# A change to a kernel

A Trainium2 kernel in Tile for eight cores. Each change is traced through the code before it is run; then its result is given, and at the end why.

## The reference

~~~python
import numpy as np
import jax
import jax.numpy as jnp
def _softmax(x, axis=-1):
    return jax.nn.softmax(x, axis=axis)
def _gelu(x):
    return jax.nn.gelu(x, approximate=True)
def _silu(x):
    return jax.nn.silu(x)
def _sigmoid(x):
    return jax.nn.sigmoid(x)
def _layernorm(x, axis=-1, eps=1e-05):
    m = jnp.mean(x, axis=axis, keepdims=True)
    v = jnp.var(x, axis=axis, keepdims=True)
    return (x - m) / jnp.sqrt(v + eps)
def _scatter_add(tgt, idx, src, axis=0):
    return tgt.at[idx].add(src)
def _segment_sum(src, seg, n):
    return jax.ops.segment_sum(src, seg, n)
kernel_name = 'mk_flamingo_gated_d1_seqx_r4_3b7e6b'
def setup_float32(seed: int=0):
    np.random.seed(seed)
    _w = jnp.asarray
    def _rec_inputs():
        import jax
        import jax.numpy as jnp
        _rk = jax.random.key(0)
        x = 7.22e-05 + 1 * jax.random.normal(jax.random.fold_in(_rk, 1), (32, 112, 256), jnp.float32)
        _lenS = 112 - jax.random.randint(jax.random.fold_in(_rk, 7), (32,), 0, max(1, 112 // 4) + 1, jnp.int32)
        _lenS2 = 375 - jax.random.randint(jax.random.fold_in(_rk, 8), (32,), 0, max(1, 375 // 4) + 1, jnp.int32)
        _ctx_1024P = jax.random.normal(jax.random.fold_in(_rk, 11), (32, 16, 256), jnp.float32)
        _ctx_1024c = jax.random.dirichlet(jax.random.fold_in(_rk, 511), 0.3 * jnp.ones((16,), jnp.float32), (32, 375))
        _ctx_1024t = jnp.einsum('bsk,bkd->bsd', _ctx_1024c, _ctx_1024P)
        _ctx_1024t = _ctx_1024t * jax.lax.rsqrt(jnp.mean(jnp.square(_ctx_1024t)) + 1e-12) * 0.953939
        ctx_1024 = 4.13588e-05 + 0.999923 * (_ctx_1024t + 0.3 * jax.random.normal(jax.random.fold_in(_rk, 611), (32, 375, 256), jnp.float32))
        _g = jax.random.normal(jax.random.fold_in(_rk, 9001), (2, 1), jnp.float32)
        _g = jnp.sign(_g) * jnp.maximum(jnp.abs(_g), 1.0) + (_g == 0) * 1.0
        g_xattn = _g[0]
        g_ffn = _g[1]
        return (x, ctx_1024, g_xattn, g_ffn)
    x, ctx_1024, g_xattn, g_ffn = _rec_inputs()
    def _L0_xattn_setup():
        import jax, jax.numpy as jnp
        import numpy as np
        EMB = 256
        HEADS = 16
        HEAD_DIM = EMB // HEADS
        key = jax.random.key(0)
        ks = jax.random.split(key, 11)
        B, S = (4, 512)
        scale = 1.0 / np.sqrt(EMB)
        inp = {'query': jax.random.normal(ks[0], (B, S, EMB), jnp.float32), 'key': jax.random.normal(ks[1], (B, S, EMB), jnp.float32), 'value': jax.random.normal(ks[2], (B, S, EMB), jnp.float32), 'Wq': jax.random.normal(ks[3], (EMB, EMB), jnp.float32) * scale, 'bq': jnp.zeros((EMB,), jnp.float32), 'Wk': jax.random.normal(ks[4], (EMB, EMB), jnp.float32) * scale, 'bk': jnp.zeros((EMB,), jnp.float32), 'Wv': jax.random.normal(ks[5], (EMB, EMB), jnp.float32) * scale, 'bv': jnp.zeros((EMB,), jnp.float32), 'Wo': jax.random.normal(ks[6], (EMB, EMB), jnp.float32) * scale, 'bo': jnp.zeros((EMB,), jnp.float32)}
        return inp
    _L0_xattn_all = _L0_xattn_setup()
    _L0_xattn_in = {k: v for k, v in _L0_xattn_all.items() if k in ('Wq', 'bq', 'Wk', 'bk', 'Wv', 'bv', 'Wo', 'bo')}
    del _L0_xattn_all
    def _L0_ffn_setup():
        import jax, jax.numpy as jnp
        import numpy as np
        B, S, D = (4, 512, 256)
        E, K = (8, 2)
        H = 352
        key = jax.random.key(0)
        kx, kr, k1, k2, k3 = jax.random.split(key, 5)
        s = 0.02
        return {'x': jax.random.normal(kx, (B, S, D), dtype=jnp.float32), 'w_router': jax.random.normal(kr, (E, D), dtype=jnp.float32) * s, 'w1': jax.random.normal(k1, (E, D, H), dtype=jnp.float32) * s, 'w2': jax.random.normal(k2, (E, H, D), dtype=jnp.float32) * s, 'w3': jax.random.normal(k3, (E, D, H), dtype=jnp.float32) * s}
    _L0_ffn_all = _L0_ffn_setup()
    _L0_ffn_in = {k: v for k, v in _L0_ffn_all.items() if k in ('w_router', 'w1', 'w2', 'w3')}
    del _L0_ffn_all
    return {'x': x, 'ctx_1024': ctx_1024, 'g_xattn': g_xattn, 'g_ffn': g_ffn, 'L0_xattn_Wq': _L0_xattn_in['Wq'], 'L0_xattn_bq': _L0_xattn_in['bq'], 'L0_xattn_Wk': _L0_xattn_in['Wk'], 'L0_xattn_bk': _L0_xattn_in['bk'], 'L0_xattn_Wv': _L0_xattn_in['Wv'], 'L0_xattn_bv': _L0_xattn_in['bv'], 'L0_xattn_Wo': _L0_xattn_in['Wo'], 'L0_xattn_bo': _L0_xattn_in['bo'], 'L0_ffn_w_router': _L0_ffn_in['w_router'], 'L0_ffn_w1': _L0_ffn_in['w1'], 'L0_ffn_w2': _L0_ffn_in['w2'], 'L0_ffn_w3': _L0_ffn_in['w3']}
def reference_float32(x, ctx_1024, g_xattn, g_ffn, L0_xattn_Wq, L0_xattn_bq, L0_xattn_Wk, L0_xattn_bk, L0_xattn_Wv, L0_xattn_bv, L0_xattn_Wo, L0_xattn_bo, L0_ffn_w_router, L0_ffn_w1, L0_ffn_w2, L0_ffn_w3):
    import jax
    import jax.numpy as jnp
    def _L0_xattn_ref(query, key, value, Wq, bq, Wk, bk, Wv, bv, Wo, bo):
        import jax, jax.numpy as jnp
        import numpy as np
        EMB = 256
        HEADS = 16
        HEAD_DIM = EMB // HEADS
        B, S, E = query.shape
        H, D = (HEADS, HEAD_DIM)
        def split_heads(x):
            return x.reshape(B, -1, H, D).transpose(0, 2, 1, 3)
        Q = split_heads(query @ Wq + bq)
        K = split_heads(key @ Wk + bk)
        V = split_heads(value @ Wv + bv)
        scores = jnp.einsum('bhqd,bhkd->bhqk', Q, K) / jnp.sqrt(jnp.float32(D))
        attn = jax.nn.softmax(scores, axis=-1)
        out = jnp.einsum('bhqk,bhkd->bhqd', attn, V)
        out = out.transpose(0, 2, 1, 3).reshape(B, S, E)
        return out @ Wo + bo
    def _L0_ffn_ref(x, w_router, w1, w2, w3):
        import jax, jax.numpy as jnp
        import numpy as np
        B, S, D = (4, 512, 256)
        E, K = (8, 2)
        H = 352
        bsz, seqlen, dim = x.shape
        xf = x.reshape(-1, dim)
        scores = jax.nn.softmax(xf @ w_router.T, axis=-1)
        expert_weights, expert_indices = jax.lax.top_k(scores, K)
        h = jax.nn.silu(jnp.einsum('td,edh->eth', xf, w1)) * jnp.einsum('td,edh->eth', xf, w3)
        y = jnp.einsum('eth,ehd->etd', h, w2)
        y_t = jnp.swapaxes(y, 0, 1)
        sel = jnp.take_along_axis(y_t, expert_indices[:, :, None], axis=1)
        out = jnp.sum(expert_weights[:, :, None] * sel, axis=1)
        return out.reshape(bsz, seqlen, dim)
    x = x + jnp.tanh(g_xattn[0]) * _L0_xattn_ref(_layernorm(x, axis=-1), ctx_1024, ctx_1024, L0_xattn_Wq, L0_xattn_bq, L0_xattn_Wk, L0_xattn_bk, L0_xattn_Wv, L0_xattn_bv, L0_xattn_Wo, L0_xattn_bo)
    x = x + jnp.tanh(g_ffn[0]) * _L0_ffn_ref(_layernorm(x, axis=-1), L0_ffn_w_router, L0_ffn_w1, L0_ffn_w2, L0_ffn_w3)
    return x
_drawn_inputs = setup_float32
def setup_float32(seed=0):
    import zlib
    import numpy as np
    out = dict(_drawn_inputs(seed))
    spreads = {'L0_xattn_bq': (0.0, 0.488),
     'L0_xattn_bk': (0.0, 0.8),
     'L0_xattn_bv': (0.0, 0.1),
     'L0_xattn_bo': (0.0, 0.1)}
    factors = {'L0_ffn_w_router': 8.0, 'L0_ffn_w1': 8.0, 'L0_ffn_w2': 8.0, 'L0_ffn_w3': 8.0}
    for name, (base, spread) in spreads.items():
        noise = np.random.default_rng([zlib.crc32(name.encode()), seed]).standard_normal(out[name].shape)
        drawn = base * np.exp(spread * noise) if base else spread * noise
        out[name] = jnp.asarray(drawn.astype(out[name].dtype))
    for name, factor in factors.items():
        out[name] = (out[name] * factor).astype(out[name].dtype)
    return out
def setup_inputs():
    return {k: jnp.asarray(v).astype(jnp.bfloat16) for k, v in setup_float32(0).items()}
def reference(**inputs):
    out = reference_float32(**{k: v.astype(jnp.float32) for k, v in inputs.items()})
    return jax.tree.map(lambda v: v.astype(jnp.bfloat16), out)
~~~

## The kernel

This version passes the check below.

~~~python
from concourse import bass, mybir
from concourse.kernels.custom_comms.operand import get_peer_info
from concourse.libnrt import PhysicalAddress, logical_to_physical_core_id
from concourse.bass_primitives import MemoryType
F32 = mybir.dt.float32
BF = mybir.dt.bfloat16
F16 = mybir.dt.float16
I32 = mybir.dt.int32
AF = mybir.ActivationFunctionType
OP = mybir.AluOpType
ET = mybir.EngineType
NB, T, D, KT, KP = 4, 112, 256, 3, 125
E, H = 8, 352
NC = E * H // 128
PLAN = """
LN3 V00 S000 CT10 O4 LN1 S001 CT11 O5 S010 LN2 S011 XN1 KP10 CT30 XN3 XN2 V01 S020 A00 QT1 CT20 S021 QP1 O6
QM11* CT21 QM10 A01 V02 V11* KP11* QT3 A02 QT2* S100 ON0 O7 QP2 S101 KP20 XB2 OT0 S110 S111 O8 QP3 QM21* QM20
XB0 S120 V10* QM31* S121 V12* KP21 S200 CT31 OP0 A10 S201 S210 KP30 A11 A12 XB1 S211 XA0* ON1 KP31 XT0 S220
OT1 QM30* S221 RO0 V20 SO0 OP1 V21 S300 GA0 S301 V22* A20 A21 SP0 S310 A22 XA1* S311 ON2 XT1 V30* S320 RO1 SO1
V31* S321 OT2 GA1 V32* A30 XB3 A31 CK0 SP1 OP2 A32 ON3 CK1 J0 XA2 C1 J2 I3 G0 G1 G2 J4 F0 OT3* XT2* F1 OP3 G3
RO2 XA3* G4 J5 SO2 J6 F2 GA2 J7 F3 XT3* F4 SP2 RO3 G5 SO3 G6 J8 GA3 G7 J9 F5 J10 F6 SP3 G8 J11 G9 G10 F7 J12
J13
"""
def input_shard_spec():
    c = ("core_a", "core_b", "hbm")
    return {"x": (c, None, None), "ctx_1024": (c, None, None)}
def kernel(tc, ins, outs):
    nc = tc.nc
    x, ctx, out = ins["x"], ins["ctx_1024"], outs[0]
    p = "L0_xattn_"
    with (
        tc.sbuf_pool(name="const", bufs=1) as cst,
        tc.sbuf_pool(name="big", bufs=1) as big,
        tc.sbuf_pool(name="work", bufs=NB) as wk,
        tc.sbuf_pool(name="small", bufs=4) as sw,
        tc.sbuf_pool(name="hidden", bufs=6) as hp,
        tc.sbuf_pool(name="fallback", bufs=1) as fb,
        tc.tile_pool(name="dram", bufs=1, space=MemoryType.DRAM) as dr,
        tc.psum_pool(name="psS", bufs=2) as psS,
        tc.psum_pool(name="psO", bufs=1) as psO,
        tc.psum_pool(name="psM", bufs=3) as psM,
        tc.manual_schedule(engines={ET.PE, ET.Activation, ET.DVE, ET.Pool, ET.SP}),
    ):
        x_sb = big.tile([T, NB, D], BF, name="x_sb")
        ctx_sb = [big.tile([KP, KT, D], BF, name=f"ctx_sb{b}") for b in range(NB)]
        W = {n: cst.tile([128, 2, D], BF, name=n) for n in ("Wk", "Wq", "Wv", "Wo")}
        rows = cst.tile([1, 3, D], BF, name="rows")
        grow = cst.tile([1, 2], BF, name="grow")
        wr_sb = cst.tile([E, D], BF, name="wr_sb")
        w1 = cst.tile([128, 2, E * H], BF, name="w1")
        w3 = cst.tile([128, 2, E * H], BF, name="w3")
        w2 = cst.tile([128, NC, D], BF, name="w2")
        def load_w(q, n):
            q.dma_start(out=W[n][:], in_=ins[p + n].rearrange("(k p) c -> p k c", p=128))
        def load_ctx(q, b):
            q.dma_start(out=ctx_sb[b][:], in_=ctx[b].rearrange("(p k) d -> p k d", k=KT))
        def load_row(q, dst, n):
            q.dma_start(out=dst, in_=ins[n].rearrange("(o c) -> o c", o=1))
        load_ctx(nc.sync, 0)
        nc.scalar.dma_start(out=x_sb[:, 0], in_=x[0])
        load_w(nc.sync, "Wk")
        load_row(nc.scalar, rows[:, 0], p + "bq")
        load_w(nc.scalar, "Wq")
        load_w(nc.sync, "Wv")
        nc.sync.dma_start(out=x_sb[:, 1:], in_=x[1:].rearrange("b t d -> t b d"))
        load_ctx(nc.sync, 1)
        load_row(nc.sync, grow[:, 0:1], "g_xattn")
        load_row(nc.sync, grow[:, 1:2], "g_ffn")
        load_row(nc.sync, rows[:, 1], p + "bv")
        load_row(nc.sync, rows[:, 2], p + "bo")
        load_w(nc.sync, "Wo")
        nc.sync.dma_start(out=wr_sb[:], in_=ins["L0_ffn_w_router"][:, :])
        load_ctx(nc.sync, 2)
        load_ctx(nc.sync, 3)
        for e0 in range(0, E, 2):
            es = slice(e0, e0 + 2)
            for w, n in ((w1, "L0_ffn_w1"), (w3, "L0_ffn_w3")):
                for k in range(2):
                    nc.sync.dma_start(out=w[:, k, e0 * H:(e0 + 2) * H].rearrange("p (e h) -> p e h", e=2),
                                      in_=ins[n][es, k * 128:(k + 1) * 128].rearrange("e p h -> p e h"))
            if e0 % 4 == 0:
                c0 = e0 // 4 * (NC // 2)
                nc.sync.dma_start(out=w2[:, c0:c0 + NC // 2],
                                  in_=ins["L0_ffn_w2"][e0:e0 + 4].rearrange("e h d -> (e h) d").rearrange("(c p) d -> p c d", p=128))
        idb = cst.tile([128, 128], BF, name="idb")
        nc.gpsimd.memset(idb[:], 0.0)
        nc.gpsimd.affine_select(out=idb[:], in_=idb[:], compare_op=OP.not_equal, fill=1.0, base=0,
                                pattern=[[-1, 128]], channel_multiplier=1)
        pi = cst.tile([128, 1], I32, name="pi")
        nc.gpsimd.iota(pi[:], pattern=[[0, 1]], base=0, channel_multiplier=1)
        onesb = cst.tile([1, 128], BF, name="onesb")
        nc.vector.memset(onesb[:], 1.0)
        onesh = cst.tile([1, T], F16, name="onesh")
        nc.vector.memset(onesh[:], 1.0)
        mhalf = cst.tile([T, NB], F32, name="mhalf")
        nc.vector.memset(mhalf[:], -0.5)
        zb = cst.tile([128, 128], BF, name="zb")
        nc.vector.memset(zb[:], 0.0)
        ebase = cst.tile([T, E], F32, name="ebase")
        nc.vector.memset(ebase[:], 2.718281828459045)
        warm = cst.tile([T, 2], F32, name="warm")
        nc.scalar.activation(warm[:], mhalf[:, :2], AF.Exp)
        ctxT = big.tile([128, 2, NB, KT, 128], BF, name="ctxT")
        nc.vector.memset(ctxT[:, :, :, :, KP:], 0.0)
        idh = cst.tile([128, 128], F16, name="idh")
        nc.vector.tensor_copy(idh[:], idb[:])
        nc.vector.tensor_scalar(pi[:], pi[:], 4, 7, OP.arith_shift_right, OP.bitwise_and)
        msk = cst.tile([128, 8], F32, name="msk")
        for v in range(8):
            nc.vector.tensor_scalar(msk[:, v:v + 1], pi[:], float(v), 0.25, OP.is_equal, OP.mult)
        mk8 = cst.tile([128, 8, T], F16, name="mk8")
        nc.vector.tensor_copy(mk8[:], msk[:].unsqueeze(2).broadcast_to([128, 8, T]))
        kT = big.tile([128, 2, NB, KT, 128], BF, name="kT")
        V = big.tile([128, NB, KT, 16, 17], BF, name="V")
        qm = big.tile([128, NB, 2, 8, T], F16, name="qm")
        P = [[big.tile([128, 16 * T + 16], BF, name=f"P{i}{k}") for k in range(KT)] for i in range(2)]
        ssum = big.tile([T, NB, 16], F32, name="ssum")
        bad = cst.tile([1, 1], I32, name="bad")
        onesc = cst.tile([T, 128], BF, name="onesc")
        nc.gpsimd.memset(onesc[:], 1.0)
        xfb = big.tile([T, NB, D], F16, name="xfb")
        gT = big.tile([E, NB, T], BF, name="gT")
        GB = big.tile([128, NB, E, T], BF, name="GB")
        gD = [dr.tile([E, T], BF, name=f"gD{b}") for b in range(NB)]
        xb = big.tile([T, NB, D], F32, name="xb")
        x1 = big.tile([T, NB, D], F32, name="x1")
        xfT = big.tile([128, 2, NB, T], F16, name="xfT")
        wrT = cst.tile([128, 2, E], BF, name="wrT")
        mine = [big.tile([T, D], BF, name=f"mine{b}") for b in range(NB)]
        cols = cst.tile([128, 2], F32, name="cols")
        tg = cst.tile([128, 2], F32, name="tg")
        live = {}
        def ln_stats(src, tag, first=False):
            st = wk.tile([T, 6], F32, name="st" + tag)
            mv = wk.tile([T, 2], F32, name="mv" + tag)
            nc.vector.bn_stats(st[:], src)
            nc.vector.bn_aggr(mv[:], st[:])
            rs = wk.tile([T, 1], F32, name="rs" + tag)
            (nc.vector if first else nc.gpsimd).tensor_scalar(rs[:], mv[:, 1:2], 1e-5, None, OP.add)
            nc.gpsimd.tensor_tensor(rs[:], rs[:], mhalf[:, :1], OP.pow)
            return mv, rs
        def ln_apply(eng, dst, src, mv, rs):
            eng.tensor_scalar(dst, src, mv[:, 0:1], rs[:, 0:1], OP.subtract, OP.mult)
        def q_ln(b):
            live["ln1", b] = ln_stats(x_sb[:, b], "a", first=b == 0)
        def q_apply(b):
            mv, rs = live["ln1", b]
            xn = wk.tile([T, D], F16, name="xn")
            ln_apply(nc.vector, xn[:], x_sb[:, b], mv, rs)
            live["xn", b] = xn
        def copy(dst, src, act):
            if act:
                nc.scalar.activation(dst, src, AF.Copy)
            else:
                nc.vector.tensor_copy(dst, src)
        def q_tr(b, act=False):
            xp = psM.tile([128, 2, T], F16, name="m")
            for k in range(2):
                nc.tensor.transpose(xp[:, k], live["xn", b][:, k * 128:(k + 1) * 128], idh[:T, :T])
            xnT = wk.tile([128, 2, T], F16, name="xnT")
            copy(xnT[:], xp[:], act)
            live["xnT", b] = xnT
        def q_mask(b, g, eng):
            eng.tensor_tensor(qm[:, b, g], live["q", b][:, g].unsqueeze(1).broadcast_to([128, 8, T]), mk8[:], OP.mult)
        def q_proj(b, gs, act=False):
            qp = psM.tile([128, 2, T], F32, name="m")
            q = wk.tile([128, 2, T], F16, name="q")
            live["q", b] = q
            for g in gs:
                for k in range(2):
                    nc.tensor.matmul(qp[:, g], lhsT=W["Wq"][:, k, g * 128:(g + 1) * 128], rhs=live["xnT", b][:, k],
                                     start=k == 0 and g == gs[0], stop=k == 1, skip_group_check=True)
            for g in gs:
                if act:
                    nc.scalar.activation(q[:, g], qp[:, g], AF.Identity, bias=cols[:, g:g + 1])
                else:
                    nc.vector.tensor_scalar(q[:, g], qp[:, g], cols[:, g:g + 1], None, OP.add)
            if b == 0:
                for g in gs:
                    for r in range(2):
                        rr = slice(r * 4, r * 4 + 4)
                        nc.vector.tensor_tensor(qm[:, b, g, rr], q[:, g].unsqueeze(1).broadcast_to([128, 4, T]), mk8[:, rr], OP.mult)
        def ctx_tr(b, k, act=False):
            cp = psM.tile([128, KT, 128], BF, name="m")
            for t in range(KT):
                nc.tensor.transpose(cp[:, t, :KP], ctx_sb[b][:, t, k * 128:(k + 1) * 128], idb[:KP, :KP])
            copy(ctxT[:, k, b, :, :KP], cp[:, :, :KP], act)
        def k_proj(b, g, act=False):
            kp = psM.tile([128, KT, 128], F32, name="m")
            for k in range(2):
                nc.tensor.matmul(kp[:], lhsT=W["Wk"][:, k, g * 128:(g + 1) * 128], rhs=ctxT[:, k, b], start=k == 0, stop=k == 1)
            copy(kT[:, g, b], kp[:], act)
        def v_proj(b, t, act=True):
            vp = psM.tile([128, 16, 16], F32, name="m")
            for k in range(2):
                nc.tensor.matmul(vp[:], lhsT=ctxT[:, k, b, t], rhs=W["Wv"][:, k], start=k == 0, stop=k == 1)
            copy(V[:, b, t, :, :16], vp[:], act)
        def scores(b, t, g):
            s = psS.tile([128, 2, 512], F32, name="s")
            for r in range(2):
                nc.tensor.matmul(s[:, r, :4 * T], lhsT=kT[:, g, b, t], rhs=qm[:, b, g, r * 4:r * 4 + 4], start=True, stop=True)
            nc.scalar.activation(
                P[b % 2][t][:, g * 8 * T:(g + 1) * 8 * T].rearrange("p (r c) -> p r c", r=2),
                s[:, :, :4 * T], AF.Exp)
        def av(b, t):
            if t == 0:
                live["o", b] = psO.tile([128, 16, 17], F32, name="o")
            o = live["o", b]
            for h in range(16):
                nc.tensor.matmul(o[:, h], lhsT=P[b % 2][t][:KP, h * T:h * T + 128], rhs=V[:KP, b, t, h],
                                 start=(t == 0 and h == 0), stop=t == KT - 1, skip_group_check=True)
        def normalize(b):
            o = live["o", b]
            rs = sw.tile([T, 16, 1], F32, name="rs")
            nc.vector.tensor_copy(ssum[:, b], o[:T, :, 16])
            nc.vector.reciprocal(rs[:], ssum[:, b].unsqueeze(2))
            on = wk.tile([T, 16, 16], F16, name="on")
            nc.vector.tensor_tensor(on[:], o[:T, :, :16], rs[:].broadcast_to([T, 16, 16]), OP.mult)
            live["on", b] = on
        def o_tr(b, act=False):
            onf = live["on", b][:].rearrange("p h d -> p (h d)")
            op = psM.tile([128, 2, T], F16, name="m")
            for k in range(2):
                nc.tensor.transpose(op[:, k], onf[:, k * 128:(k + 1) * 128], idh[:T, :T])
            oT = wk.tile([128, 2, T], F16, name="oT")
            copy(oT[:], op[:], act)
            live["oT", b] = oT
        def o_proj(b):
            oT = live["oT", b]
            ap = psM.tile([T, D], F32, name="m")
            for k in range(2):
                nc.tensor.matmul(ap[:], lhsT=oT[:, k], rhs=W["Wo"][:, k], start=k == 0, stop=k == 1)
            nc.vector.scalar_tensor_tensor(x1[:, b], ap[:], tg[:T, 0:1], xb[:, b], OP.mult, OP.add)
            live["ln2", b] = ln_stats(x1[:, b], "b")
        def xf_apply(b, eng):
            ln_apply(eng, xfb[:, b], x1[:, b], *live["ln2", b])
        def xf_tr(b, act=False):
            fp = psM.tile([128, 2, T], F16, name="m")
            for k in range(2):
                nc.tensor.transpose(fp[:, k], xfb[:, b, k * 128:(k + 1) * 128], idh[:T, :T])
            copy(xfT[:, :, b], fp[:], act)
        def router(b):
            lp = psM.tile([T, E], F32, name="m")
            for k in range(2):
                nc.tensor.matmul(lp[:], lhsT=xfT[:, k, b], rhs=wrT[:, k], start=k == 0, stop=k == 1)
            l = sw.tile([T, E], F32, name="l")
            nc.vector.tensor_copy(l[:], lp[:])
            m8 = sw.tile([T, 8], F32, name="m8")
            nc.vector.max(m8[:], l[:])
            ex = sw.tile([T, E], F32, name="ex")
            nc.vector.tensor_scalar(ex[:], l[:], m8[:, 0:1], None, OP.subtract)
            sm = sw.tile([T, 1], F32, name="sm")
            live["r", b] = l, m8, ex, sm
        def soft(b):
            _, _, ex, sm = live["r", b]
            if b < 2:
                nc.scalar.activation(ex[:], ex[:], AF.Exp, accum_out=sm[:])
            else:
                nc.gpsimd.tensor_tensor(ex[:], ebase[:], ex[:], OP.pow)
        def gates(b):
            l, m8, ex, sm = live["r", b]
            if b > 1:
                nc.vector.reduce_sum(sm[:], ex[:], axis=mybir.AxisListType.X)
            nc.vector.reciprocal(sm[:], sm[:])
            nc.vector.scalar_tensor_tensor(ex[:], l[:], m8[:, 1:2], ex[:], OP.is_ge, OP.mult)
            g = sw.tile([T, E], BF, name="g")
            nc.vector.tensor_scalar(g[:], ex[:], sm[:], tg[:T, 1:2], OP.mult, OP.mult)
            live["g", b] = g
        def spread(b):
            gp = psM.tile([E, T], BF, name="m")
            nc.tensor.transpose(gp[:], live["g", b][:], idb[:T, :T])
            nc.vector.tensor_copy(gT[:, b], gp[:])
            nc.sync.dma_start(out=gD[b][:], in_=gT[:, b])
            nc.sync.dma_start(out=GB[:, b], in_=gD[b][:].unsqueeze(0).broadcast_to([128, E, T]))
        def check_sums(b0, b1):
            n = (b1 - b0) * 16
            src = ssum[:, b0:b1].rearrange("p b h -> p (b h)")
            cl = sw.tile([T, n], F32, name=f"cl{b0}")
            nc.vector.tensor_scalar(cl[:], src, 1e25, 1e-15, OP.min, OP.max)
            nc.vector.tensor_tensor(live["off"][:, b0 * 16:b1 * 16], cl[:], src, OP.not_equal)
        def check_count():
            cp = psM.tile([1, NB * 16], F32, name="m")
            nc.tensor.matmul(cp[:], lhsT=onesc[:, :1], rhs=live["off"][:], start=True, stop=True)
            nc.vector.reduce_max(bad[:], cp[:], axis=mybir.AxisListType.X)
        def check_load():
            live["bad"] = nc.values_load(bad[:], min_val=0, max_val=128)
        def exact_attention():
            on = live["on", NB - 1]
            onf = on[:].rearrange("p h d -> p (h d)")
            with tc.For_i(0, NB, 1) as b:
                with tc.For_i(0, 2, 1) as g:
                    kc = fb.tile([128, 1, 1, KT, KP], BF, name="kc")
                    nc.vector.tensor_copy(kc[:], kT[:, bass.ds(g, 1), bass.ds(b, 1), :, :KP])
                    with tc.For_i(0, 8, 1) as v:
                        qc = fb.tile([128, 1, 1, 1, T], F16, name="qc")
                        nc.vector.tensor_copy(qc[:], qm[:, bass.ds(b, 1), bass.ds(g, 1), bass.ds(v, 1)])
                        h = g * 8 + v
                        vh = fb.tile([KP, 1, KT, 1, 17], BF, name="vh")
                        nc.vector.tensor_copy(vh[:], V[:KP, bass.ds(b, 1), :, bass.ds(h, 1)])
                        sp = psM.tile([T, KT, KP], F32, name="m")
                        nc.tensor.matmul(sp[:], lhsT=qc[:, 0, 0, 0], rhs=kc[:, 0, 0], start=True, stop=True)
                        mx = fb.tile([T, 1], F32, name="mx")
                        nc.vector.reduce_max(mx[:], sp[:].rearrange("p k c -> p (k c)"), axis=mybir.AxisListType.X)
                        nc.vector.tensor_scalar(mx[:], mx[:], -1.0, None, OP.mult)
                        pe = fb.tile([T, KT, KP], BF, name="pe")
                        nc.scalar.activation(pe[:], sp[:], AF.Exp, bias=mx[:])
                        tp = psM.tile([KP, KT, 128], BF, name="m")
                        for t in range(KT):
                            nc.tensor.transpose(tp[:, t, :T], pe[:, t], idb[:T, :T])
                        pT = fb.tile([KP, KT, T], BF, name="pT")
                        nc.vector.tensor_copy(pT[:], tp[:, :, :T])
                        op = psM.tile([T, 17], F32, name="m")
                        for t in range(KT):
                            nc.tensor.matmul(op[:], lhsT=pT[:, t], rhs=vh[:, 0, t, 0], start=t == 0, stop=t == KT - 1)
                        rc = fb.tile([T, 1], F32, name="rc")
                        nc.vector.reciprocal(rc[:], op[:, 16:17])
                        nc.vector.tensor_scalar(on[:, bass.ds(h, 1)], op[:, :16].unsqueeze(1), rc[:], None, OP.mult)
                op = psM.tile([128, 2, T], F16, name="m")
                for k in range(2):
                    nc.tensor.transpose(op[:, k], onf[:, k * 128:(k + 1) * 128], idh[:T, :T])
                oT = fb.tile([128, 2, T], F16, name="oT")
                nc.vector.tensor_copy(oT[:], op[:])
                ap = psM.tile([T, D], F32, name="m")
                for k in range(2):
                    nc.tensor.matmul(ap[:], lhsT=oT[:, k], rhs=W["Wo"][:, k], start=k == 0, stop=k == 1)
                xr = fb.tile([T, 1, D], F32, name="xr")
                nc.vector.scalar_tensor_tensor(xr[:, 0], ap[:], tg[:T, 0:1], xb[:, bass.ds(b, 1)][:, 0], OP.mult, OP.add)
                nc.vector.tensor_copy(x1[:, bass.ds(b, 1)], xr[:])
                st = fb.tile([T, 6], F32, name="st")
                mv = fb.tile([T, 2], F32, name="mv")
                nc.vector.bn_stats(st[:], xr[:, 0])
                nc.vector.bn_aggr(mv[:], st[:])
                rs = fb.tile([T, 1], F32, name="rs")
                nc.gpsimd.tensor_scalar(rs[:], mv[:, 1:2], 1e-5, None, OP.add)
                nc.gpsimd.tensor_tensor(rs[:], rs[:], mhalf[:, :1], OP.pow)
                xf = fb.tile([T, 1, D], F16, name="xf")
                ln_apply(nc.vector, xf[:, 0], xr[:, 0], mv, rs)
                nc.vector.tensor_copy(xfb[:, bass.ds(b, 1)], xf[:])
                fp = psM.tile([128, 2, T], F16, name="m")
                for k in range(2):
                    nc.tensor.transpose(fp[:, k], xf[:, 0, k * 128:(k + 1) * 128], idh[:T, :T])
                fT = fb.tile([128, 2, 1, T], F16, name="fT")
                nc.vector.tensor_copy(fT[:, :, 0], fp[:])
                nc.vector.tensor_copy(xfT[:, :, bass.ds(b, 1)], fT[:])
                lp = psM.tile([T, E], F32, name="m")
                for k in range(2):
                    nc.tensor.matmul(lp[:], lhsT=fT[:, k, 0], rhs=wrT[:, k], start=k == 0, stop=k == 1)
                l = fb.tile([T, E], F32, name="l")
                nc.vector.tensor_copy(l[:], lp[:])
                m8 = fb.tile([T, 8], F32, name="m8")
                nc.vector.max(m8[:], l[:])
                ex = fb.tile([T, E], F32, name="ex")
                nc.vector.tensor_scalar(ex[:], l[:], m8[:, 0:1], None, OP.subtract)
                nc.gpsimd.tensor_tensor(ex[:], ebase[:], ex[:], OP.pow)
                sm = fb.tile([T, 1], F32, name="sm")
                nc.vector.reduce_sum(sm[:], ex[:], axis=mybir.AxisListType.X)
                nc.vector.reciprocal(sm[:], sm[:])
                nc.vector.scalar_tensor_tensor(ex[:], l[:], m8[:, 1:2], ex[:], OP.is_ge, OP.mult)
                ge = fb.tile([T, E], F32, name="ge")
                nc.vector.tensor_scalar(ge[:], ex[:], sm[:], tg[:T, 1:2], OP.mult, OP.mult)
                gd = fb.tile([T, E, T], BF, name="gd")
                nc.vector.tensor_tensor(gd[:], idb[:T, :T].unsqueeze(1).broadcast_to([T, E, T]),
                                        ge[:].unsqueeze(2).broadcast_to([T, E, T]), OP.mult)
                for i in range(2):
                    gp = psM.tile([128, 1, E // 2, T], F32, name="m")
                    nc.tensor.matmul(gp[:, 0], lhsT=onesc[:], rhs=gd[:, i * 4:i * 4 + 4], start=True, stop=True)
                    nc.vector.tensor_copy(GB[:, bass.ds(b, 1), i * 4:i * 4 + 4], gp[:])
        wp = psS.tile([128, 2, 512], F32, name="s")
        def keep_warm(n):
            for _ in range(n):
                nc.tensor.matmul(wp[:, 0, :128], lhsT=zb[:], rhs=zb[:], start=True, stop=True)
        keep_warm(24)
        q_ln(0)
        for i in range(2):
            for k in range(KT):
                nc.gpsimd.memset(P[i][k][:, 16 * T:], 0.0)
        nc.gpsimd.memset(V[:, :, :, :, 16:17], 1.0)
        ctx_tr(0, 0)
        ctx_tr(0, 1, act=True)
        q_apply(0)
        cp = psO.tile([128, 2], F32, name="o")
        for i in range(2):
            nc.tensor.matmul(cp[:, i:i + 1], lhsT=rows[:, 0, i * 128:(i + 1) * 128], rhs=onesb[:, :1],
                             start=i == 0, stop=True, skip_group_check=True)
        nc.vector.tensor_copy(cols[:], cp[:])
        keep_warm(7)
        q_tr(0)
        k_proj(0, 0, act=True)
        q_proj(0, (0,), act=False)
        k_proj(0, 1, act=True)
        q_proj(0, (1,), act=False)
        def once(i):
            if i == 4:
                gp = psM.tile([128, 2], F32, name="m")
                nc.tensor.matmul(gp[:], lhsT=onesb[:], rhs=grow[:], start=True, stop=True)
                nc.scalar.activation(tg[:], gp[:], AF.Tanh)
            elif i == 5:
                bvc = psM.tile([128, 2], F32, name="m")
                for k in range(2):
                    nc.tensor.matmul(bvc[:, k:k + 1], lhsT=rows[:, 1, k * 128:(k + 1) * 128], rhs=onesb[:, :1],
                                     start=k == 0, stop=True, skip_group_check=True)
                bvs = cst.tile([128, 2], BF, name="bvs")
                nc.vector.tensor_copy(bvs[:], bvc[:])
                live["bvs"] = bvs
            elif i == 6:
                bvs = live["bvs"]
                bp = psM.tile([1, D], F32, name="m")
                for k in range(2):
                    nc.tensor.matmul(bp[:], lhsT=bvs[:, k:k + 1], rhs=W["Wo"][:, k], start=k == 0, stop=k == 1)
                brow = cst.tile([1, D], F16, name="brow")
                nc.vector.tensor_tensor(brow[:], bp[:], rows[:, 2], OP.add)
                live["brow"] = brow
            elif i == 7:
                bb = psM.tile([T, D], F32, name="m")
                nc.tensor.matmul(bb[:], lhsT=onesh[:], rhs=live["brow"][:], start=True, stop=True)
                bbs = cst.tile([T, D], F32, name="bbs")
                nc.vector.tensor_scalar(bbs[:], bb[:], tg[:T, 0:1], None, OP.mult)
                live["bbs"] = bbs
            elif i == 8:
                wrp = psM.tile([128, 2, E], BF, name="m")
                for k in range(2):
                    nc.tensor.transpose(wrp[:, k], wr_sb[:, k * 128:(k + 1) * 128], idb[:E, :E])
                nc.vector.tensor_copy(wrT[:], wrp[:])
        def up(ps, w, c, rhs, start):
            for k in range(2):
                nc.tensor.matmul(ps, lhsT=w[:, k, c * 128:(c + 1) * 128], rhs=rhs[:, k], start=start and k == 0, stop=k == 1, skip_group_check=True)
        def pair_mm(c, bs, s):
            n = len(bs) * T
            rhs = xfT[:, :, bs[0]:bs[0] + len(bs)]
            for i, ps in enumerate(s):
                up(ps[:, :n], w1, c + i, rhs, True)
                up(ps[:, n:2 * n], w3, c + i, rhs, False)
        def banks():
            s = psS.tile([128, 2, 512], F32, name="s")
            return s, [s[:, 0], s[:, 1]]
        def pair_act(s):
            n = 2 * T
            sl = sw.tile([128, 2, n], BF, name="sla")
            h3 = sw.tile([128, 2, n], BF, name="h3")
            hs = hp.tile([128, 2, n], BF, name="hsa")
            nc.scalar.activation(sl[:], s[:, :, :n], AF.Silu)
            nc.scalar.activation(h3[:], s[:, :, n:2 * n], AF.Copy)
            nc.vector.tensor_tensor(hs[:], h3[:], sl[:], OP.mult)
            return hs
        def width(c):
            return 4 if c == NC - 6 else 2
        GL = big.tile([128, 2, 6, T], BF, name="GL")
        def last_gates():
            for b in (2, 3):
                for i in range(6):
                    for lo, hi, e in owners(NC - 6 + i):
                        nc.gpsimd.tensor_copy(GL[lo:hi, b - 2, i], GB[lo:hi, b, e])
        def single(c, b):
            n = width(c) * T
            i0 = c - NC + 6
            s = psS.tile([128, 2, 512], F32, name="s")
            q = (psO if i0 == 0 else psM).tile([128, n], F32, name="o" if i0 == 0 else "m")
            for ps, w in ((s[:, 0], w1), (q, w3)):
                for m in range(width(c)):
                    up(ps[:, m * T:(m + 1) * T], w, c + m, xfT[:, :, b], m == 0)
            sl = sw.tile([128, n], BF, name=f"slb{n}")
            hs = hp.tile([128, n // T, T], BF, name=f"hsb{n}")
            flat = hs[:].rearrange("p m t -> p (m t)")
            nc.scalar.activation(sl[:], s[:, 0, :n], AF.Silu)
            nc.vector.tensor_tensor(flat, q[:], GL[:, b - 2, i0:i0 + width(c)].rearrange("p m t -> p (m t)"), OP.mult)
            nc.vector.tensor_tensor(flat, flat, sl[:], OP.mult)
            return hs
        def owners(c):
            got = []
            for q in range(4):
                e = (c * 128 + q * 32) // H
                if got and got[-1][2] == e and got[-1][0] in (0, 64):
                    got[-1][1] = q * 32 + 32
                else:
                    got.append([q * 32, q * 32 + 32, e])
            return got
        def gating(job, hs):
            c, bs = job
            b0, nb = (bs, 1) if isinstance(bs, int) else (bs[0], len(bs))
            if nb == 1:
                return
            todo = {}
            for i in range(2):
                for lo, hi, e in owners(c + i):
                    todo.setdefault((lo, hi), []).append((i, e))
            if len(todo) > 1:
                todo = {}
                cuts = sorted({v for i in range(2) for lo, hi, _ in owners(c + i) for v in (lo, hi)})
                for lo, hi in zip(cuts, cuts[1:]):
                    todo[lo, hi] = [(i, ((c + i) * 128 + lo) // H) for i in range(2)]
            for (lo, hi), parts in todo.items():
                while parts:
                    i, e = parts[0]
                    m = 1
                    while m < len(parts) and parts[m] == (i + m, e):
                        m += 1
                    pr = slice(lo, hi)
                    dst = hs[pr, i:i + m].rearrange("p m (b t) -> p m b t", b=nb)
                    g = GB[pr, b0:b0 + nb, e].unsqueeze(1).broadcast_to([hi - lo, m, nb, T])
                    nc.vector.tensor_tensor(dst, dst, g, OP.mult)
                    parts = parts[m:]
        def down(y, c, lhs, first, last):
            nc.tensor.matmul(y, lhsT=lhs, rhs=w2[:, c], start=first, stop=last, skip_group_check=True)
        jobs = [(c, [0, 1]) for c in range(0, NC, 2)] + [(c, [2, 3]) for c in range(0, NC - 6, 2)]
        jobs += [(c, b) for b in (2, 3) for c in (NC - 6, NC - 2)]
        done = []
        y = {}
        def flush(j):
            c, bs = jobs[j]
            hs = done[j]
            if j == 0:
                yy = psO.tile([T, 2, D], F32, name="o")
                y[0], y[1] = yy[:, 0], yy[:, 1]
            elif c == 0:
                y[2], y[3] = [psM.tile([T, D], F32, name="m")[:] for _ in range(2)]
            if isinstance(bs, int):
                for i in range(width(c)):
                    down(y[bs], c + i, hs[:, i], False, c + i == NC - 1)
            else:
                for i in range(2):
                    for k, b in enumerate(bs):
                        down(y[b], c + i, hs[:, i, k * T:(k + 1) * T], c + i == 0 and b != 1, c + i == NC - 1)
            if c + (width(c) if isinstance(bs, int) else 2) == NC:
                for b in ([bs] if isinstance(bs, int) else bs):
                    nc.vector.tensor_tensor(mine[b][:], y[b], x1[:, b], OP.add)
        def pair_again(j):
            for i in range(2):
                s = psM.tile([128, 512], F32, name="m")
                pair_mm(jobs[j][0] + i, jobs[j][1], [s])
                sl = fb.tile([128, 2 * T], BF, name="sla")
                nc.scalar.activation(sl[:], s[:, :2 * T], AF.Silu)
                nc.vector.tensor_tensor(done[j][:, i], s[:, 2 * T:4 * T], sl[:], OP.mult)
        gated = set()
        def job(i, count=False):
            a, bs = jobs[i]
            if isinstance(bs, int):
                done.append(single(a, bs))
            else:
                s, halves = banks()
                pair_mm(a, bs, halves)
                if count:
                    check_count()
                done.append(pair_act(s))
        def checked_job(i):
            a, bs = jobs[i]
            check_load()
            s, halves = banks()
            pair_mm(a, bs, halves)
            with tc.If(live["bad"] != 0, preferred_fallthrough_block=False):
                exact_attention()
                for k in range(i):
                    pair_again(k)
                    if k in gated:
                        gating(jobs[k], done[k])
                pair_mm(a, bs, halves)
            done.append(pair_act(s))
        def gate(i):
            if i not in gated:
                gated.add(i)
                gating(jobs[i], done[i])
        live["off"] = sw.tile([T, NB * 16], BF, name="off")
        pool, vec = nc.gpsimd, nc.vector
        step = {
            "S": lambda a, v: scores(*a),
            "V": lambda a, v: v_proj(*a, act=not v),
            "A": lambda a, v: av(*a),
            "ON": lambda a, v: normalize(*a),
            "CT": lambda a, v: ctx_tr(*a, act=v),
            "LN": lambda a, v: q_ln(*a),
            "XN": lambda a, v: q_apply(*a),
            "QT": lambda a, v: q_tr(*a, act=v),
            "QP": lambda a, v: q_proj(*a, (0, 1)),
            "QM": lambda a, v: q_mask(*a, pool if v else vec),
            "KP": lambda a, v: k_proj(*a, act=v),
            "OT": lambda a, v: o_tr(*a, act=v),
            "OP": lambda a, v: o_proj(*a),
            "XB": lambda a, v: pool.tensor_tensor(xb[:, a[0]], live["bbs"][:], x_sb[:, a[0]], OP.add),
            "XA": lambda a, v: xf_apply(*a, vec if v else pool),
            "XT": lambda a, v: xf_tr(*a, act=v),
            "RO": lambda a, v: router(*a),
            "SO": lambda a, v: soft(*a),
            "GA": lambda a, v: gates(*a),
            "SP": lambda a, v: spread(*a),
            "O": lambda a, v: once(*a),
            "CK": lambda a, v: check_sums(*((0, 3) if a[0] == 0 else (3, 4))),
            "J": lambda a, v: job(*a),
            "C": lambda a, v: job(*a, count=True),
            "I": lambda a, v: checked_job(*a),
            "G": lambda a, v: gate(*a),
            "F": lambda a, v: flush(*a),
        }
        flushed = 0
        for word in PLAN.split():
            name = word.rstrip("*").rstrip("0123456789")
            digits = word[len(name):].rstrip("*")
            step[name]([int(digits)] if name in "CIJGF" else [int(d) for d in digits], word.endswith("*"))
            flushed += name == "F"
        last_gates()
        n = len(jobs)
        for i in range(len(done), n - 4):
            while len(gated) < i - 1:
                gate(len(gated))
            job(i)
            while flushed < i - 2:
                flush(flushed)
                flushed += 1
        def flush_to(i):
            nonlocal flushed
            while flushed <= i:
                gate(flushed)
                flush(flushed)
                flushed += 1
        gate(n - 6)
        for i, f in ((n - 4, n - 6), (n - 3, n - 5), (n - 2, n - 3), (n - 1, n - 1)):
            gate(min(i - 1, n - 5))
            job(i)
            flush_to(f)
        every = [big.tile([T, 8, D], BF, name=f"every{b}") for b in range(NB)]
        o = out.rearrange("(r b) t d -> b t r d", r=8)
        with tc.collective(replica_groups=[list(range(8))], shared_outs=[t[:] for t in every], sems=NB) as cc:
            for arm in tc.SwitchCoreId([ET.Pool, ET.SP]):
                rank = arm.logical % 8
                base = arm.logical - rank
                def address(r):
                    return PhysicalAddress.from_phys(logical_to_physical_core_id(base + r, arm.node_id_4), arm.pa.node_id)
                if rank:
                    peer = get_peer_info(arm.pa, address(0))
                    for b in range(NB):
                        cc.remote_dma(every[b][:, rank], mine[b][:], remote_sem=cc.sems[b], pid=peer.peer_pid,
                                      routing_id=peer.peer_routing_id, dma_engine_mask=peer.peer_dma_mask)
                else:
                    cc.wait_entry_barrier(synchronizes=[t[:] for t in every])
                    total = sum(bin(get_peer_info(address(r), arm.pa).peer_dma_mask).count("1") for r in range(1, 8))
                    for b in range(NB):
                        cc.wait_inc(cc.sems[b], total, acquire=[every[b][:]])
                        nc.sync.dma_start(out=o[b, :, 0], in_=mine[b][:])
                        nc.sync.dma_start(out=o[b, :, 1:], in_=every[b][:, 1:])
~~~

## The check

Each version is built for the chip and then run in the instruction-level simulator with its race detector on. The run must end, and the outputs must be finite and agree with the reference within bounds. A version can fail by a data race, a semaphore race, a deadlock, NaN or inf, wrong values, a read of memory that it has not written, or a refusal by the build. The simulator fills memory that was never written with NaN and refuses most reads of bytes that still belong to an earlier tile. Tile gives a tile its slot at its first write; tiles of one tag take their slots in the order in which the code first writes them, while other ready work may be reordered; a deadlock over slots is found when the kernel is built.

## Change 1, to the kernel above

~~~diff
--- before.py
+++ after.py
@@ -17,7 +17,7 @@
 QM11* CT21 QM10 A01 V02 V11* KP11* QT3 A02 QT2* S100 ON0 O7 QP2 S101 KP20 XB2 OT0 S110 S111 O8 QP3 QM21* QM20
 XB0 S120 V10* QM31* S121 V12* KP21 S200 CT31 OP0 A10 S201 S210 KP30 A11 A12 XB1 S211 XA0* ON1 KP31 XT0 S220
 OT1 QM30* S221 RO0 V20 SO0 OP1 V21 S300 GA0 S301 V22* A20 A21 SP0 S310 A22 XA1* S311 ON2 XT1 V30* S320 RO1 SO1
-V31* S321 OT2 GA1 V32* A30 XB3 A31 CK0 SP1 OP2 A32 ON3 CK1 J0 XA2 C1 J2 I3 G0 G1 G2 J4 F0 OT3* XT2* F1 OP3 G3
+V31* S321 OT2 GA1 V32* A30 XB3 A31 CK0 SP1 OP2 A32 ON3 CK1 J0 XA2 J2 C1 I3 G0 G1 G2 J4 OT3* F0 XT2* F1 OP3 G3
 RO2 XA3* G4 J5 SO2 J6 F2 GA2 J7 F3 XT3* F4 SP2 RO3 G5 SO3 G6 J8 GA3 G7 J9 F5 J10 F6 SP3 G8 J11 G9 G10 F7 J12
 J13
 """
~~~

### Trace

1. The diff changes one line of `PLAN`, in two places.
 - Hunk part a: `C1 J2 I3` becomes `J2 C1 I3`. It touches the psS tag "s", the psM tile "m" of `check_count`, the tags `sla`, `h3` and `hsa`, and the list `done`.
 - Hunk part b: `F0 OT3*` becomes `OT3* F0`. It touches the psO tag "o" (`yy`), one psM slot for `op`, and the PE order.

2. Part a, the count. `check_count` reads `live["off"]` and writes `bad`. `CK0` and `CK1` still precede `J0`, so both halves of `off` (columns 0..47 and 48..63) are written. `C1` still precedes `I3`, whose `check_load` reads `bad`. On DVE, `reduce_max` now follows the multiply of the J2 word, and its source `cp` comes from a PE matmul issued after job 1's matmuls. No cycle: the multiply waits only on Activation, which waits only on the earlier matmuls. This closes.

3. Part a, slots. Tag "s" has two slots, used in turn by J0, J2, C1 and I3. Each is freed by the two activations of its own `pair_act`, issued before the next tile of that slot. `hsa` has six slots. J0, J2, C1, I3, J4 and J5 fill them, and the seventh first write, J6, comes after `F0` and `F1`, as before. This closes as to space and deadlock.

4. Part a, indices. Does `done` keep its meaning? `job(i)` takes `a, bs = jobs[i]` but ends in `done.append(pair_act(s))`; it never writes at index i. By hand:
 - J0: `jobs[0] = (0, [0, 1])`, and `done[0]` holds chunks 0 and 1.
 - J2: `jobs[2] = (4, [0, 1])`, and `len(done)` is 1, so `done[1]` holds chunks 4 and 5.
 - C1: `jobs[1] = (2, [0, 1])`, so `done[2]` holds chunks 2 and 3.
 - I3: `done[3]` holds chunks 6 and 7, as it should. J4 and all later words append at their own number, up to the last.
 So entries 1 and 2 are exchanged.

5. The readers. `G1` runs `gating(jobs[1], done[1])`, with c = 2: chunk 2 (rows 256..383) takes the gates of experts 0 and 1, split at row 352, or partition 96. Chunk 3 takes expert 1. The data are hidden rows 512..767, which belong to expert 1 up to row 703 and to expert 2 after it. `F1` calls `flush(1)`, where `down(y[b], c + i, hs[:, i, ...])` multiplies by `w2[:, 2]` and `w2[:, 3]`. Hidden rows 512..767 therefore meet the output weights of rows 256..511. `G2` and `F2` make the opposite error. Shapes match, so no builder rule or simulator guard speaks.

6. Could the fallback mend it? In `checked_job(3)`, `pair_again(k)` writes `done[k]` from `jobs[k][0]`, which would put the right chunks into entries 1 and 2. It runs only under `tc.If(live["bad"] != 0, ...)`. `bad` is nonzero only if a softmax sum leaves 1e-15..1e25. Normalized queries, weights of scale 1/16, the 0.25 mask and biases of spread 0.488 and 0.8 give scores of order one and sums of order some hundreds. The branch is not taken on these inputs, so the exchange stands.

7. Size. 512 of 2816 hidden rows are misused, for batches 0 and 1 of every core. The FFN weights have spread 0.16, so with 256 normalized inputs the two projections have spread about 2.6, and an expert's output is of several units. Tokens routed to experts 0, 1 or 2 get wrong terms of that order, scaled by gate and `tanh(g_ffn)` of at least 0.76. Rounding cannot hide that.

8. Part b. `OT3*` reads `live["on", 3]`, written by `ON3` (and by the fallback before it), and takes a psM slot that its Activation copy frees. `F0` needs the psO slot of `o` for batch 3, whose readers are the DVE instructions of `ON3`, long before. `F0` also needs `G0`, which still precedes it. `oT` is read by `OP3`, after both. PE program order merely puts two transposes before four down matmuls. This closes.

9. Weighing: no race, slot cycle or unwritten read arises. The exchange in `done` is certain on every schedule with `bad` zero, and gives finite but wrong rows for batches 0 and 1. The forecast is wrong values.

Verdict before the run: it gives wrong values (chance of passing: 2 in 100).

### Result

The version gave wrong values.

~~~text
AssertionError: relative error 4.342221e-01 > 2e-2
assert 0.434222131040014 < 0.02
~~~

## Trying a fix

Steps 4 and 5 hold: done.append puts job 2 into done[1] and job 1 into done[2], which fits the relative error 0.434222131040014 against the bound 0.02. Each result must be stored under its job number; the three append lines do it while the new order stays.

~~~diff
--- before.py
+++ after.py
@@ -504,5 +504,5 @@
         jobs = [(c, [0, 1]) for c in range(0, NC, 2)] + [(c, [2, 3]) for c in range(0, NC - 6, 2)]
         jobs += [(c, b) for b in (2, 3) for c in (NC - 6, NC - 2)]
-        done = []
+        done = {}
         y = {}
         def flush(j):
@@ -535,5 +535,5 @@
             a, bs = jobs[i]
             if isinstance(bs, int):
-                done.append(single(a, bs))
+                done[i] = single(a, bs)
             else:
                 s, halves = banks()
@@ -541,5 +541,5 @@
                 if count:
                     check_count()
-                done.append(pair_act(s))
+                done[i] = pair_act(s)
         def checked_job(i):
             a, bs = jobs[i]
@@ -554,5 +554,5 @@
                         gating(jobs[k], done[k])
                 pair_mm(a, bs, halves)
-            done.append(pair_act(s))
+            done[i] = pair_act(s)
         def gate(i):
             if i not in gated:
~~~

Gating, flush and pair_again now find each job's own chunks, and len(done) still counts the jobs for the tail loop. The second hsa tile now belongs to job 2, released by F2; J7, the eighth first write, follows F2, and J8 follows F1, so six slots suffice. The emitted instructions otherwise keep the order that ran to the end. A second hidden value error is the small risk left. Chance of passing: 95 in 100.

The patched version passed the check.

The run confirms the cure: results stored by job number pass with both `J2 C1` and `OT3* F0` kept, so nothing of the change is given up and no order is added. It does not test part b alone, and the patched version was not run on a chip. The tail loop still starts at `len(done)`, which is right only while the job words in `PLAN` leave no number out.

## Why change 1 failed

The deciding rule comes from the code: `job(i)` and `checked_job(i)` filled `done` by call order, while `gate`, `flush`, `pair_again` and the fallback of `checked_job` take entries by job number. Before the change `J0 C1 J2 I3` ran in numeric order, and only that made the two agree. The arithmetic is the program's own, so a chip would compute the same wrong rows (not run).

The trace in hindsight. The forecast was right, by the real cause; steps 4 and 5 decided it and hold. Recounted: the expert split inside chunk 2 is 352 - 256 = 96, and four chunks of 128 rows make 512 of 22 × 128 = 2816.

One clause of step 6 is false: it counts the bias of spread 0.8, which is `L0_xattn_bk`, but the kernel never loads it, and `k_proj` copies `kp` into `kT` without a bias. The estimate of scores of order one does not need that bias.

Step 6 kept `bad` at zero by that estimate, and step 7 estimated magnitudes. The failing result shows the exchange far above the bound and fits the branch not being taken; `bad` is not printed. Steps 2, 3 and 8 are borne out on the simulator in the combination tested: the patched version keeps both parts of the change and passes. The trace named no second fault, and the run of the patched version shows none.

To carry over. When a schedule string is reordered, check whether each step stores its result by its own number or by append; if by append, steps whose results are later read by index must keep their numeric order, or the store must be made by number.
